# A change to a kernel

A Trainium2 kernel in raw Bass. Each change is traced through the code before it is run; then its result is given, and at the end why.

## The inputs

From the reference program:

~~~python
kernel_name = 'mk_xattn_ffn_d4_seqx_r8_d4c251'
~~~

The reference program's inputs, by name, type and shape:

~~~text
x: float32 [32, 64, 128]
ctx_768: float32 [32, 64, 96]
mask_BxS_bf1: bool [32, 64]
mask_BxS2_bf1: bool [32, 64]
L0_xattn_Wq: float32 [128, 128]
L0_xattn_bq: float32 [128]
L0_xattn_Wk: float32 [96, 128]
L0_xattn_bk: float32 [128]
L0_xattn_Wv: float32 [96, 128]
L0_xattn_bv: float32 [128]
L0_xattn_Wo: float32 [128, 128]
L0_xattn_bo: float32 [128]
L0_ffn_w1: float32 [512, 128]
L0_ffn_conv_w: float32 [512, 1, 3]
L0_ffn_conv_b: float32 [512]
L0_ffn_w2: float32 [128, 512]
L1_xattn_Wq: float32 [128, 128]
L1_xattn_Wk: float32 [96, 128]
L1_xattn_Wv: float32 [96, 128]
L1_xattn_W_film_in: float32 [128, 256]
L1_xattn_b_film_in: float32 [256]
L1_xattn_W_film_out: float32 [128, 256]
L1_xattn_b_film_out: float32 [256]
L1_xattn_g_norm_in: float32 [128]
L1_xattn_b_norm_in: float32 [128]
L1_xattn_g_norm_out: float32 [128]
L1_xattn_b_norm_out: float32 [128]
L1_xattn_g_ffn: float32 [128]
L1_xattn_b_ffn: float32 [128]
L1_xattn_W1: float32 [128, 512]
L1_xattn_b1: float32 [512]
L1_xattn_W2: float32 [512, 128]
L1_xattn_b2: float32 [128]
L1_xattn_log_dt: float32 [128]
L1_xattn_A_re: float32 [128, 64]
L1_xattn_A_im: float32 [128, 64]
L1_xattn_C_re: float32 [128, 64]
L1_xattn_C_im: float32 [128, 64]
L1_xattn_D_skip: float32 [128]
L1_xattn_mod_gate: float32 []
L1_ffn_gate_w: float32 [128, 8]
L1_ffn_w1: float32 [8, 128, 512]
L1_ffn_b1: float32 [8, 512]
L1_ffn_w2: float32 [8, 512, 128]
L1_ffn_b2: float32 [8, 128]
L2_xattn_W_d2v: float32 [128, 96]
L2_xattn_b_d2v: float32 [128]
L2_xattn_W_img: float32 [128, 128]
L2_xattn_b_img: float32 [128]
L2_xattn_W_txt: float32 [128, 128]
L2_xattn_b_txt: float32 [128]
L2_xattn_W_att0: float32 [64, 128]
L2_xattn_b_att0: float32 [64]
L2_xattn_W_att1: float32 [64, 128]
L2_xattn_b_att1: float32 [64]
L2_xattn_W_f1: float32 [512, 256]
L2_xattn_b_f1: float32 [512]
L2_xattn_W_f2: float32 [128, 512]
L2_xattn_b_f2: float32 [128]
L2_ffn_w_gate: int32 [384, 128]
L2_ffn_w_up: int32 [384, 128]
L2_ffn_w_down: int32 [128, 384]
L3_xattn_w_q: float32 [128, 1024]
L3_xattn_w_k: float32 [96, 1024]
L3_xattn_w_v: float32 [96, 1024]
L3_xattn_w_o: float32 [1024, 128]
L3_xattn_b_o: float32 [128]
L3_ffn_gate_w: float32 [512, 128]
L3_ffn_up_w: float32 [512, 128]
L3_ffn_down_w: float32 [128, 512]
L3_ffn_s_in: float32 [1]
L3_ffn_s_in_down: float32 [1]
~~~

## The kernel

This version passes the check below. Parts that the changes do not touch are left out, as marked.

~~~python
from contextlib import ExitStack
import concourse.bass as bass
from concourse import mybir
import numpy as np
F32 = mybir.dt.float32
BF16 = mybir.dt.bfloat16
I32 = mybir.dt.int32
U8 = mybir.dt.uint8
ALU = mybir.AluOpType
ACT = mybir.ActivationFunctionType
AX = mybir.AxisListType
P = 128
B, S, D, DC = 32, 64, 128, 96
N = B * S
NT = N // P
CH = 512
# ... lines 17 to 21 left out
    out, at = {}, 0
# ... lines 23 to 61 left out
        self.ctxT = self.sb("ctxT", [DC + 1, N])
# ... lines 63 to 65 left out
        self.ident = self.sb("identity", [P, P])
        self.ones = self.sb("ones", [P, P])
# ... lines 68 to 71 left out
        self.rows = self.sb("bias_rows", [1, NROWS])
        self.padded_kernel = self.sb("s4d_padded_kernel", [P, 2 * S])
# ... lines 74 to 93 left out
    def sb(self, name, shape, dt=F32):
        return self.ctx.enter_context(self.nc.sbuf_tensor(name, shape, dt))
    def sem(self, name):
        return self.ctx.enter_context(self.nc.semaphore(name))
    def w(self, pack, name, rows=P):
        a, b = PACKS[pack][0][name]
        return self.pack[pack][0:rows, a:b]
# ... lines 101 to 103 left out
class Scratch:
    def __init__(self, core, stage):
        self.core, self.stage, self.stack, self.sems = core, stage, ExitStack(), []
# ... lines 107 to 113 left out
    def sb(self, name, shape, dt=F32):
        return self.stack.enter_context(self.core.nc.sbuf_tensor(f"{self.stage}_{name}", shape, dt))
    def ps(self, name, shape, dt=F32):
        bank = 2048 // (2 if dt == BF16 else 4)
        n = int(np.prod(shape[1:]))
        flat = self.stack.enter_context(self.core.nc.psum_tensor(f"{self.stage}_{name}", [P, -(-n // bank) * bank], dt))
        view = flat[0:shape[0], 0:n]
        if len(shape) == 2:
            return view
        axes = "abcd"[:len(shape) - 1]
        return view.rearrange(f"p ({' '.join(axes)}) -> p {' '.join(axes)}", **dict(zip(axes, shape[1:])))
# ... lines 125 to 127 left out
    def sems_of(self, names):
        return [self.sem(n) for n in names.split()]
def has(i, ahead, n):
    return not isinstance(i, int) or 0 <= i + ahead < n
def peeled(eng, n, body, last=1):
# ... lines 133 to 137 left out
def wide(ap, shape):
    return ap.broadcast_to(shape)
# ... lines 140 to 185 left out
        sp.dma_start(tile[:], d["rows"][0, a:b].partition_broadcast(P)).then_inc(core.out_bias_loaded, 16)
# ... lines 187 to 195 left out
    for half in range(2):
        sp.dma_start(core.swapped_wo[half * S:(half + 1) * S], d["l3x"][(1 - half) * S:(2 - half) * S, a:b])\
            .then_inc(core.swapped_wo_loaded, 16)
class Named:
    def __init__(self, s, name):
        self.s, self.name = s, name
    def sb(self, name, *a):
        return self.s.sb(f"{self.name}_{name}", *a)
    def sem(self, name):
        return self.s.sem(f"{self.name}_{name}")
    def sems_of(self, names):
        return [self.sem(n) for n in names.split()]
class Normed:
    def __init__(self, core, s, tiles=TC, stream=None):
        self.stream, self.tiles = stream or core.stream, tiles
# ... lines 211 to 218 left out
class NormedOnScalar:
    def __init__(self, core, s, free, tiles=TC, stream=None):
        self.stream, self.tiles, self.free = stream or core.stream, tiles, free
# ... lines 222 to 224 left out
        self.minus_ready, self.xn_ready = s.sem("minus_mean_rstd_ready"), s.sem("xn_ready")
# ... lines 226 to 228 left out
    def on_scalar(self, act, c):
        x = self.stream
        if c == 0:
            act.wait_ge(self.minus_ready, 1)
        elif self.free is not None:
            act.wait_ge(self.free, c)
        for i in range(self.tiles):
            t = c * self.tiles + i
            last = act.activation(self.xn[:, i, :], x.data[:, t, :], ACT.Identity, bias=self.minus[:, t:t + 1],
                                  scale=x.rstd[:, t:t + 1])
        last.then_inc(self.xn_ready, 1)
STORE_STEPS = 4
class TileStore:
    def __init__(self, core, s, sem, stream=None, tiles=1):
        self.stream, self.sem, self.tiles = stream or core.stream, sem, tiles
# ... lines 244 to 263 left out
def token_rstd(core, s, stream=None):
# ... lines 265 to 276 left out
def stage_l0_xattn(core):
    nc = core.nc
    H, DH = 16, 8
    J = H // 2
    HG = H // 2
# ... lines 282 to 284 left out
    with Scratch(core, "l0x") as s:
# ... lines 286 to 288 left out
        qT = s.sb("qT", [P, P])
        kT = s.sb("kT", [P, P])
        groupmask = s.sb("groupmask", [P, HG])
        kspread = s.sb("kspread", [P, 2, HG, S])
        E = [s.sb(f"E{u}", [P, H, S]) for u in range(2)]
# ... lines 294 to 306 left out
        p_scores = s.ps("p_scores", [P, 2, HG, S])
        p_probsT = s.ps("p_probsT", [P, J, P])
        p_v = s.ps("p_v", [P, 2, J * DH])
# ... lines 310 to 322 left out
        with nc.Block() as block:
# ... lines 324 to 327 left out
            def _(pe):
# ... lines 329 to 338 left out
                def queries(t):
                    pe.wait_ge(kT_ready, t + 1)
                    pe.wait_ge(xnT_ready, t + 1)
                    pe.matmul(p_in[:, 1, :], w("Wq"), xnT[:], start=True, stop=True).then_inc(q_done, 1)
# ... lines 343 to 353 left out
                def values(t):
                    if t:
                        pe.wait_ge(v_ready, 2 * t)
                    for b in range(2):
                        for a in range(2):
                            last = pe.matmul(p_v[a * S:(a + 1) * S, b, :],
                                             core.ctxT[0:DC + 1, t * P + b * S:t * P + (b + 1) * S], wv[:, a, :],
                                             start=True, stop=True)
                    last.then_inc(v_done, 1)
# ... lines 363 to 461 left out
            def _(act):
# ... lines 463 to 474 left out
                def queries(t):
                    act.wait_ge(q_done, t + 1)
                    if t:
                        act.wait_ge(scores_done, t)
                    act.activation(qT[:], p_in[:, 1, :], ACT.Identity, bias=w("bq")).then_inc(qT_ready, 1)
# ... lines 480 to 484 left out
                def values(t):
                    act.wait_ge(v_done, t + 1)
                    if t:
                        act.wait_ge(pv_done, t)
                    for a in range(2):
                        rows = slice(a * S, (a + 1) * S)
                        act.copy(cells(t, rows)[:, :, :, a * DH:(a + 1) * DH],
                                 p_v[rows, :, :].rearrange("p b (j d) -> p b j d", d=DH)).then_inc(v_ready, 1)
                def probs(t):
# ... lines 494 to 520 left out
            def _(pool):
# ... lines 522 to 530 left out
                    last = pool.tensor_copy(groupmask[g * S:(g + 1) * S], w("headmask")[g * S:(g + 1) * S, g * HG:(g + 1) * HG])
                last.then_inc(mask_ready, 1)
                pool.wait_ge(mask_ready, 2)
                def spread(t):
                    pool.wait_ge(kT_ready, t + 1)
                    if t:
                        pool.wait_ge(scores_done, t)
                    for b in range(2):
                        pool.tensor_tensor(kspread[:, b, :, :], wide(kT[:, b * S:(b + 1) * S].unsqueeze(1), [P, HG, S]),
                                           wide(groupmask[:].unsqueeze(2), [P, HG, S]), ALU.mult).then_inc(kspread_ready, 1)
# ... lines 541 to 553 left out
class S4dKernel:
# ... lines 555 to 558 left out
        self.core = core
# ... lines 560 to 566 left out
        self.dt_ready, self.angle_ready, self.sines_ready, self.inv_ready, self.vector_steps, self.pool_steps = (
            s.sem(n) for n in ("dt_ready", "angle_ready", "sines_ready", "inv_ready", "vector_steps", "pool_steps"))
    def on_scalar(self, act):
        v = self.v
        act.wait_ge(self.core.pack_loaded["l1s"], 16)
        act.activation(self.dt[:], self.w("log_dt"), ACT.Exp).then_inc(self.dt_ready, 1)
        act.wait_ge(self.angle_ready, 1)
        act.activation(v["sin"], v["r"], ACT.Sin).then_inc(self.sines_ready, 1)
        act.activation(v["half"], v["r"], ACT.Sin, scale=0.5).then_inc(self.sines_ready, 1)
# ... lines 576 to 590 left out
    def on_gpsimd(self, pool):
# ... lines 592 to 594 left out
        def ts(out, a, s1, s2, op0, op1=ALU.bypass):
            st.done(pool.tensor_scalar(out, a, s1, s2, op0, op1))
# ... lines 597 to 658 left out
def stage_l0_ffn(core):
# ... lines 660 to 663 left out
    with Scratch(core, "l0f") as s:
# ... lines 665 to 689 left out
        (wabs_ready, wsum_done, wq_ready, pads_ready, xq_ready, x_turned, xqT_ready, deq1_ready,
         spread1_done, spread1_ready, h_done, hpad_ready, taps_ready, conv_done, g_ready, top_ready, top_turned,
         up2_ready, spread2_done, hq_ready, y_done, up_ready, raised_ready, peak2_ready, scaled, x_done, stats_ready,
         ints_ready, steps_sem) = s.sems_of(
# ... lines 694 to 699 left out
        with nc.Block() as block:
            @block.tensor
            def _(pe):
                pe.wait_ge(wabs_ready, 2)
                pe.matmul(p_y[:, 0, 0:2], core.ones[:], wabs[:], start=True, stop=True).then_inc(wsum_done, 1)
                pe.wait_ge(wq_ready, 2)
                def spread(out, column, done):
                    for i in range(TC):
                        last = pe.matmul(out[:, i, :], wide(column[:, i:i + 1], [P, P]), core.ident[:], start=True, stop=True)
                    last.then_inc(done, 1)
# ... lines 710 to 763 left out
            def _(dve):
                s4d.start_on_vector(dve)
                st = Steps(dve, steps_sem)
# ... lines 767 to 781 left out
                def quantized(c):
                    dve.wait_ge(norm.xn_ready, c + 1)
# ... lines 784 to 820 left out
                def hidden_quantized(c):
                    dve.wait_ge(spread2_done, c + 1)
                    gc = g[c % 2]
                    dve.tensor_tensor(gc[:], gc[:], wide(p_top[:].rearrange("p i n -> p (i n)").unsqueeze(1), [P, K, CH]), ALU.mult)\
# ... lines 825 to 851 left out
            def _(act):
                on_act_rstd(act)
                s4d.on_scalar(act)
# ... lines 855 to 864 left out
                def first(c):
                    act.wait_ge(x_turned, c + 1)
                    act.copy(xqT[:], p_x[:].rearrange("p i n -> p (i n)")).then_inc(xqT_ready, 1)
                    act.wait_ge(spread1_done, c + 1)
                    act.copy(spread1[:], p_spread[:].rearrange("p i n -> p (i n)")).then_inc(spread1_ready, 1)
# ... lines 870 to 874 left out
                norm.on_scalar(act, 0)
# ... lines 876 to 878 left out
                norm.on_scalar(act, 1)
                first(0)
                for c in range(NC):
# ... lines 882 to 887 left out
                    if c + 2 < NC:
                        norm.on_scalar(act, c + 2)
# ... lines 890 to 893 left out
            def _(pool):
# ... lines 895 to 898 left out
                pool.tensor_tensor(taps[:], wide(core.ident[:].unsqueeze(1), [P, K * 3, P]),
                                   wide(w("conv_w").unsqueeze(2), [P, K * 3, P]), ALU.mult).then_inc(taps_ready, 1)
                s4d.on_gpsimd(pool)
UNSEEN = -1e30
TAKEN = -3e38
def stage_l1_attention(core, film_ctxT, mod, film, toeplitz, lags):
    nc = core.nc
    H, DH, TOPK = 4, 32, 32
    ROUNDS = TOPK // 8
    SCALE = DH ** -0.5
    w = lambda name, rows=P: core.w("l1x", name, rows)
    with Scratch(core, "l1a") as s:
        on_act_rstd, on_dve_rstd = token_rstd(core, s)
        xn = s.sb("xn", [P, D])
# ... lines 913 to 939 stand in the diff
        def tiles(eng, body):
            for t in range(NT):
                body(t)
        with nc.Block() as block:
            @block.tensor
            def _(pe):
# ... lines 946 to 1003 stand in the diff
                film.on_tensor(pe, p_film, NT - 1)
            @block.vector
            def _(dve):
                on_dve_rstd(dve)
                st = Steps(dve, steps_sem)
                st.done(dve.tensor_tensor(var2[:], core.rstd[:], core.rstd[:], ALU.mult))
                dve.tensor_tensor(var2[:], var2[:], core.mv[:, :, 1], ALU.mult).then_inc(var2_ready, 1)
                dve.wait_ge(core.masks_loaded, 48)
                st.done(dve.tensor_scalar(unseen[:], core.kv_mask[:], -1.0, -UNSEEN, ALU.add, ALU.mult))
                dve.wait_ge(std2_ready, 1)
                st.done(dve.reciprocal(rstd2[:], std2[:]))
                st.done(dve.tensor_tensor(rstd2[:], rstd2[:], core.rstd[:], ALU.mult))
                for out, rstd in ((minus, core.rstd), (minus2, rstd2)):
                    dve.scalar_tensor_tensor(out[:], core.mv[:, :, 0], -1.0, rstd[:], ALU.mult, ALU.mult).then_inc(minus_ready, 1)
                film.columns_on_vector(dve)
                PRE, PER = st.n, 2 * ROUNDS
                def film_context(t):
                    dve.wait_ge(c_done, t + 1)
                    dve.scalar_tensor_tensor(film_ctxT[:, bass.ts(t, P)], p_c[:], 1.0 / H, core.text_mask[:, bass.ts(t, P)],
                                             ALU.mult, ALU.mult).then_inc(c_ready, 1)
                def body(t):
                    st = Steps(dve, steps_sem, t * PER + PRE)
                    dve.wait_ge(scores_done, t + 1)
                    if has(t, -1):
                        dve.wait_ge(shifted, t)
                    dve.tensor_tensor(score[:], p_scores[:], wide(unseen[:, t, :].unsqueeze(1), [P, H, S]), ALU.add)\
                        .then_inc(score_ready, 1)
                    dve.wait_ge(score_ready, t + 1)
                    for r in range(ROUNDS):
                        src = left if r else score
                        for h in range(H):
                            last = dve.max(best[:, r, h, :], src[:, h, :])
                        if r == 0:
                            last.then_inc(best_ready, 1)
                            dve.wait_ge(best_ready, t + 1)
                        else:
                            st.done(last)
                        for h in range(H):
# ... lines 1042 to 1050 stand in the diff
                    st.done(dve.tensor_reduce(total[:], E[:], AX.X, ALU.add))
# ... lines 1052 to 1057 stand in the diff
                on_act_rstd(act)
                act.wait_ge(var2_ready, 1)
                act.activation(std2[:], var2[:], ACT.Sqrt, bias=core.eps[:, 0:1]).then_inc(std2_ready, 1)
                def normed(t):
                    act.activation(xn[:], core.x[:, t, :], ACT.Identity, bias=minus[:, t:t + 1], scale=core.rstd[:, t:t + 1])\
                        .then_inc(xn_ready, 1)
# ... lines 1064 to 1120 stand in the diff
                        pool.wait_ge(A_turned, t)
                    pool.tensor_tensor(probs[:], E[:], wide(inv[:].unsqueeze(2), [P, H, S]), ALU.mult).then_inc(probs_ready, 1)
                def body(t):
                    if has(t, -1):
                        normalize(t - 1)
# ... lines 1126 to 1143 stand in the diff
            @block.sync
            def _(sp):
                toeplitz.on_sync(sp, lags)
class Film:
    def __init__(self, core, sb, sem, film_ctxT, mod, room):
        self.core, self.film_ctxT, self.mod = core, film_ctxT, mod
        self.w = lambda name: core.w("l1x", name)
        self.columns = sb("film_columns", [P, 6])
        self.diagonals, self.by_token = room[:, 0:4, :], room[:, 4:6, :]
        self.spread = sb("film_spread", [P, 6, P])
        self.weights = sb("film_weights", [P, 2, D])
        self.weights_out = sb("film_weights_out", [P, 2, D])
        (self.columns_ready, self.diagonals_ready, self.spread_done, self.spread_ready, self.weights_ready, self.normed_twice,
         self.film_done, self.by_token_ready, self.modulated) = (
            sem("film_" + n) for n in ("columns_ready diagonals_ready spread_done spread_ready weights_ready normed_twice "
                                       "film_done by_token_ready modulated").split())
    def columns_on_vector(self, dve):
        core, w, c = self.core, self.w, self.columns
# ... lines 1162 to 1168 left out
    def diagonals_on_gpsimd(self, pool):
        w, ident = self.w, self.core.ident
        pool.wait_ge(self.columns_ready, 6)
        pool.tensor_tensor(self.diagonals, wide(ident[:].unsqueeze(1), [P, 4, P]),
                           wide(self.columns[:, 2:6].unsqueeze(2), [P, 4, P]), ALU.mult).then_inc(self.diagonals_ready, 1)
        for n, name in enumerate(("g_in", "b_in")):
            pool.tensor_tensor(self.weights_out[:, n, :], ident[:], wide(w(name), [P, P]), ALU.mult).then_inc(self.diagonals_ready, 1)
    def weights_on_gpsimd(self, pool):
        w, gate = self.w, self.core.w("l1s", "gate")
        pool.wait_ge(self.spread_ready, 2)
        pool.tensor_tensor(self.weights[:], wide(w("film_in")[:, 0:D].unsqueeze(1), [P, 2, D]), self.spread[:, 4:6, :], ALU.mult)\
            .then_inc(self.weights_ready, 1)
        pool.wait_ge(self.weights_ready, 1)
        pool.tensor_tensor(self.weights[:, 1, :], self.weights[:, 1, :], w("film_in")[:, D:2 * D], ALU.add).then_inc(self.weights_ready, 1)
        pool.wait_ge(self.weights_ready, 2)
        pool.tensor_scalar(self.weights[:], self.weights[:], gate, None, ALU.mult).then_inc(self.weights_ready, 1)
        pool.tensor_scalar(self.weights_out[:].rearrange("p n d -> p (n d)"), w("film_out"), gate, None, ALU.mult)\
# ... lines 1186 to 1212 stand in the diff
        pool.tensor_tensor(f, f, self.spread[:, 2:4, :], ALU.add).then_inc(self.modulated, 1)
        pool.wait_ge(self.normed_twice, t + 1)
        pool.wait_ge(self.modulated, 3 * t + 1)
        pool.tensor_tensor(mod[:, t, :], mod[:, t, :], f[:, 0, :], ALU.mult).then_inc(self.modulated, 1)
        pool.wait_ge(self.modulated, 3 * t + 2)
        pool.tensor_tensor(mod[:, t, :], mod[:, t, :], f[:, 1, :], ALU.add).then_inc(self.modulated, 1)
class Toeplitz:
    GROUPS = 4
    def __init__(self, core, sb, sem):
        self.matrix = sb("toeplitz", [P, S, D])
        self.lags = core.nc.dram_tensor("s4d_lags", (2 * S, D), F32, kind="Internal").ap()
        self.turned, self.lags_ready, self.lags_written = (sem("toeplitz_" + n) for n in ("turned", "lags_ready", "lags_written"))
        self.loaded = [sem(f"toeplitz_loaded{g}") for g in range(self.GROUPS)]
    def on_sync(self, sp, lags):
        sp.wait_ge(self.lags_ready, 1)
        sp.dma_start(self.lags, lags).then_inc(self.lags_written, 16)
        sp.wait_ge(self.lags_written, 16)
        for m in range(S):
            src = self.lags[S - m:2 * S - m, :].rearrange("n d -> (n d)").partition_broadcast(2)
            sp.dma_start(self.matrix[m:P:S].rearrange("p n d -> p (n d)"), src).then_inc(self.loaded[m % self.GROUPS], 16)
def stage_l1_mix(core, film, toeplitz, text):
    nc = core.nc
    BLOCK = D // NC
    with Scratch(core, "l1m") as s:
# ... lines 1237 to 1241 left out
        p_film = s.ps("p_film", [P, 2, TC, 2 * D])
        minus_ready, film_done, out_ready, z_ready, z_offset, conv_done, scaled_ready, stored, stats_ready = s.sems_of(
            "minus_ready film_done out_ready z_ready z_offset conv_done scaled_ready stored stats_ready")
        with nc.Block() as block:
            @block.tensor
            def _(pe):
                def film_out(c):
                    if c >= 2:
                        pe.wait_ge(out_ready, 2 * (c - 1))
                    for i in range(TC):
                        t = c * TC + i
                        last = pe.matmul(p_film[:, c % 2, i, :], film.film_ctxT[:, t * P:(t + 1) * P],
                                         film.weights_out[:].rearrange("p n d -> p (n d)"), start=True, stop=True)
                    last.then_inc(film_done, 1)
                def convolved(b):
                    for d in range(b * BLOCK, (b + 1) * BLOCK):
                        for half in range(2):
                            rows = slice(half * S, (half + 1) * S)
                            last = pe.matmul(p_y[rows, d, :], toeplitz.matrix[rows, :, d], film.mod[rows, :, d], start=True, stop=True)
# ... lines 1261 to 1263 left out
                for loaded in toeplitz.loaded:
                    pe.wait_ge(loaded, 16 * S // toeplitz.GROUPS)
# ... lines 1266 to 1270 left out
            def _(act):
                act.wait_ge(minus_ready, 1)
# ... lines 1273 to 1277 left out
            def _(pool):
                for c in range(NC):
                    at = slice(c * TC, (c + 1) * TC)
                    pool.wait_ge(z_ready, c + 1)
                    pool.tensor_tensor(z[:, at, :], z[:, at, :], wide(film.spread[:, 1, :].unsqueeze(1), [P, TC, D]), ALU.add)\
                        .then_inc(z_offset, 1)
            @block.vector
            def _(dve):
                dve.scalar_tensor_tensor(minus[:], core.mv[:, :, 0], -1.0, core.rstd[:], ALU.mult, ALU.mult).then_inc(minus_ready, 1)
                for c in range(NC):
                    at = slice(c * TC, (c + 1) * TC)
                    dve.wait_ge(film_done, c + 1)
                    dve.tensor_tensor(scale_out[:, at, :], p_film[:, c % 2, :, 0:D], wide(film.spread[:, 0, :].unsqueeze(1), [P, TC, D]),
                                      ALU.add).then_inc(out_ready, 1)
                    dve.wait_ge(z_offset, c + 1)
                    dve.tensor_tensor(z[:, at, :], z[:, at, :], p_film[:, c % 2, :, D:2 * D], ALU.add).then_inc(out_ready, 1)
                for b in range(NC):
                    ds = slice(b * BLOCK, (b + 1) * BLOCK)
# ... lines 1296 to 1310 left out
def stage_l1_ffn(core, text, moe):
# ... lines 1312 to 1314 left out
    with Scratch(core, "l1f") as s:
# ... lines 1316 to 1322 left out
        xn_ready, x_turned, hT_ready, h_done, g_ready, y_done, stored = s.sems_of(
            "xn_ready x_turned hT_ready h_done g_ready y_done stored")
        store = TileStore(core, s, stored, text, TC)
        moe.tables(s)
        level2 = TernaryWeights(core, s, s.ps("bank", [P, CH]))
        with nc.Block() as block:
# ... lines 1329 to 1336 left out
            def _(pe):
                pe.wait_ge(core.rows_loaded, 16)
                moe.on_tensor(pe)
                def turn(c):
                    pe.wait_ge(xn_ready, c + 1)
                    for i in range(TC):
                        last = pe.transpose(p_x[:, i, :], norm.xn[:, i, :], core.ident[:])
# ... lines 1344 to 1380 left out
            def _(dve):
                on_dve_rstd(dve)
                def body(c):
                    if has(c, 1, NC):
                        dve.wait_ge(x_turned, c + 1)
                        norm(dve, c + 1).then_inc(xn_ready, 1)
# ... lines 1387 to 1390 left out
                norm(dve, 0).then_inc(xn_ready, 1)
# ... lines 1392 to 1394 left out
    with Scratch(core, "l1o") as s:
# ... lines 1396 to 1400 left out
        rows_done, rows_ready, xn_ready, xb_ready, scaled_ready, stored = s.sems_of(
            "rows_done rows_ready xn_ready xb_ready scaled_ready stored")
        store = TileStore(core, s, stored, tiles=TC)
        with nc.Block() as block:
# ... lines 1405 to 1412 left out
            def _(pool):
                def chunk(c):
# ... lines 1415 to 1418 left out
                    pool.wait_ge(xn_ready, c + 1)
                    pool.tensor_tensor(scaled[:], norm.xn[:], wide(gain[:].unsqueeze(1), [P, TC, D]), ALU.mult).then_inc(scaled_ready, 1)
# ... lines 1421 to 1425 left out
            def _(dve):
# ... lines 1427 to 1430 left out
                def body(c):
                    dve.wait_ge(xb_ready, c + 1)
                    dve.wait_ge(scaled_ready, c + 1)
                    if has(c, 1, NC):
                        norm(dve, c + 1).then_inc(xn_ready, 1)
                    store(dve, c, lambda out: dve.tensor_tensor(out, xb[:], scaled[:], ALU.add))
                norm(dve, 0).then_inc(xn_ready, 1)
                peeled(dve, NC, body)
def stage_l1_xattn(core, moe):
    nc = core.nc
    with ExitStack() as stack:
        sb = lambda name, shape: stack.enter_context(nc.sbuf_tensor(f"l1_{name}", shape, F32))
        text = Stream(sb, "text")
        with ExitStack() as inner:
            held = lambda name, shape: inner.enter_context(nc.sbuf_tensor(f"l1_{name}", shape, F32))
            film_ctxT, mod = held("film_ctxT", [P, N]), held("mod", [P, NT, D])
            film, toeplitz = Film(core, held, core.sem, film_ctxT, mod, text.data[:, 0:6, :]), Toeplitz(core, held, core.sem)
# ... lines 1448 to 1450 left out
class Dispatch:
# ... lines 1452 to 1455 left out
        self.core, self.E = core, E
        self.lower, self.before = sb("lower", [P, P]), sb("before", [P, NT, E])
        self.same, self.incl, self.base = sb("same", [P, E]), sb("incl", [E, E]), sb("base", [E, NT, E])
# ... lines 1459 to 1464 left out
    def tables(self, s):
        self.p_count = s.ps("p_count", [P, 41])
        self.blank = s.sb("blank", [P, self.TILES, self.WIDTH])
        self.same_ready, self.blanked, self.drawn, self.counted, self.read = s.sems_of("same_ready blanked drawn counted read")
    def on_gpsimd(self, pool):
        core, E = self.core, self.E
        pool.memset(self.blank[:], 0.0).then_inc(self.blanked, 1)
        above = dict(fill=0.0, base=0, channel_multiplier=-1, compare_op=ALU.is_gt)
        pool.affine_select(out=self.lower[:], in_=core.ones[:], pattern=[[1, P]], **above).then_inc(self.drawn, 1)
# ... lines 1474 to 1478 left out
    def on_tensor(self, pe):
        core = self.core
        pe.wait_ge(self.drawn, 1)
        pe.matmul(self.p_count[:, 0:40], core.ones[:], self.lower[:, 0:40], start=True, stop=True)
        pe.matmul(self.p_count[:, 40:41], self.lower[:], core.ones[:, 0:1], start=True, stop=True).then_inc(self.counted, 1)
    def on_vector(self, dve):
        core, E = self.core, self.E
# ... lines 1486 to 1504 left out
def stage_l1_experts(core, moe, images):
    nc = core.nc
    E, K, J = 8, 4, moe.TILES
# ... lines 1508 to 1511 left out
    with ExitStack() as stack:
        def kept(name, shape, dt=F32):
            return stack.enter_context(nc.sbuf_tensor(f"l1g_{name}", shape, dt))
        rows = kept("rows", [P, NT, 2, moe.WIDTH])
# ... lines 1516 to 1644 left out
        with Scratch(core, "l1gb") as s:
# ... lines 1646 to 1654 left out
            p_c = p_x[0][0:E, :].rearrange("p (i n) -> p i n", n=P)
# ... lines 1656 to 1668 left out
            with nc.Block() as block:
                @block.sync
                def _(sp):
                    def weights(j):
# ... lines 1673 to 1771 left out
                def _(act):
                    def weights(c):
# ... lines 1774 to 1838 left out
class TernaryWeights:
    def __init__(self, core, s, bank):
        self.core, self.bank, s = core, bank, Named(s, "ternary")
        self.w = lambda name: core.w("l2x", name)
        self.sums, self.over, self.under = (s.sb(n, [P, 7]) for n in ("sums", "over", "under"))
        self.negative = s.sb("negative", [P, 1024])
        self.sums_ready, self.sums_done, self.sums_read, self.rows_done, self.steps = (
            s.sem(n) for n in ("sums_ready", "sums_done", "sums_read", "rows_done", "steps"))
    def on_tensor(self, pe, slot):
        core = self.core
        if slot == 1:
            pe.wait_ge(self.sums_ready, 7)
            pe.matmul(self.bank[:, 0:7], core.ones[:], self.sums[:], start=True, stop=True).then_inc(self.sums_done, 1)
        if slot == 2:
            pe.wait_ge(self.sums_read, 1)
            for a, name in enumerate(("l2_att0", "l2_att1", "l2_f2")):
                last = pe.matmul(self.bank[:, a * D:(a + 1) * D], core.ones_row[:], core.row(name), start=True, stop=True)
            last.then_inc(self.rows_done, 1)
# ... lines 1857 to 1863 left out
        core = self.core
# ... lines 1865 to 1891 left out
class GlobalScale:
    def __init__(self, core, s, bank=None, peaks=None):
        self.core = core
        self.peaks = s.sb("peaks", [P, P]) if peaks is None else peaks
        self.one = s.sb("peak", [1, 1])
        bank = s.ps("p_peaks", [P, CH]) if bank is None else bank
        self.p_row, self.p_all = bank[:, 0:P], bank[:, P:P + 1]
        self.peaks_ready, self.row_done, self.one_ready, self.all_done = s.sems_of("peaks_ready row_done one_ready all_done")
    def on_tensor(self, pe, n):
        core = self.core
        pe.wait_ge(self.peaks_ready, n + 1)
        pe.transpose(self.p_row[:], self.peaks[:], core.ident[:]).then_inc(self.row_done, 1)
        pe.wait_ge(self.one_ready, n + 1)
        pe.matmul(self.p_all[:], core.ones_row[:], self.one[:], start=True, stop=True).then_inc(self.all_done, 1)
# ... lines 1906 to 1911 left out
class Images:
    def __init__(self, core, sb):
        self.core = core
# ... lines 1915 to 1929 left out
    def on_tensor(self, pe, part):
        wq = self.core.ternary
        if part == 0:
            self.gs.on_tensor(pe, 0)
            pe.wait_ge(self.ctxq_ready, 1)
            for c in range(2):
                pe.matmul(self.p_mm[c][:], wq[D2V][0:DC, :], self.ctxq[0:DC, c * CH:(c + 1) * CH], start=True, stop=True)\
                    .then_inc(self.vis_done, 1)
            for c in range(2, NC):
                pe.wait_ge(self.vis_ready, c - 1)
                pe.matmul(self.p_mm[c % 2][:], wq[D2V][0:DC, :], self.ctxq[0:DC, c * CH:(c + 1) * CH], start=True, stop=True)\
                    .then_inc(self.vis_done, 1)
        if part == 1:
            self.gs.on_tensor(pe, 1)
            pe.wait_ge(self.visq_ready, 1)
            pe.wait_ge(self.vis_ready, NC)
            for c in range(NC):
                if c >= 2:
                    pe.wait_ge(self.img_ready, c - 1)
                pe.matmul(self.p_mm[c % 2][:], wq[IMG][:], self.visq[:, c * CH:(c + 1) * CH], start=True, stop=True)\
                    .then_inc(self.img_done, 1)
        if part == 2:
            self.gs.on_tensor(pe, 2)
    def on_scalar(self, act, part):
        which, done, ready, out, bias = ((("vis", self.vis_done, self.vis_ready, self.vis, "b_d2v"),
                                          ("img", self.img_done, self.img_ready, self.img, "b_img"))[part])
        act.wait_ge(self.deq_ready, part + 1)
        if part == 1:
            act.wait_ge(self.visq_ready, 1)
        for c in range(NC):
            act.wait_ge(done, c + 1)
            act.activation(out[:, c * CH:(c + 1) * CH], self.p_mm[c % 2][:], ACT.Identity, bias=self.w(bias),
                           scale=self.deq[which][:, 0:1]).then_inc(ready, 1)
# ... lines 1963 to 1966 left out
        core, gs, wmean, deq = self.core, self.gs, self.core.ternary_mean, self.deq
# ... lines 1968 to 1998 left out
def stage_l2_xattn(core, images):
    nc = core.nc
    w = lambda name, rows=P: core.w("l2x", name, rows)
    with ExitStack() as stack:
# ... lines 2003 to 2012 left out
        with Scratch(core, "l2a") as s:
# ... lines 2014 to 2020 left out
            steps_sem, xn_ready, k_done, k_ready, xq_ready, x_turned, xqT_ready, zeroed = s.sems_of(
# ... lines 2022 to 2084 left out
        with Scratch(core, "l2b") as s:
# ... lines 2086 to 2088 left out
            E = [s.sb(f"E{u}", [P, TC, 2, S]) for u in range(PAIR)]
# ... lines 2090 to 2098 left out
            def steps(body):
# ... lines 2100 to 2208 left out
        with Scratch(core, "l2c") as s:
# ... lines 2210 to 2217 left out
            steps_sem, zeroed, fq_ready, deq_ready, h_done, h_ready, hr_ready, hq_ready, xb_ready, y_done, stored = s.sems_of(
# ... lines 2219 to 2301 left out
def stage_l2_ffn(core):
    nc = core.nc
    F, K = 384, 3
    with Scratch(core, "l2f") as s:
# ... lines 2306 to 2312 left out
        w_ready, xn_ready, x_turned, xnT_ready, gate_done, g_ready, up_done, h_ready, y_done, stored = s.sems_of(
# ... lines 2314 to 2377 left out
def stage_l3_xattn(core):
    nc = core.nc
    H, DH = 16, 64
    J = H // 2
# ... lines 2382 to 2384 left out
    with Scratch(core, "l3x") as s:
        on_act_rstd, on_dve_rstd = token_rstd(core, s)
        xn, xnT = s.sb("xn", [P, D]), s.sb("xnT", [P, P])
        qT = s.sb("qT", [P, J, P])
        kT = [s.sb(f"kT{u}", [P, J, P]) for u in range(2)]
# ... lines 2390 to 2408 left out
        with nc.Block() as block:
            @block.tensor
            def _(pe):
# ... lines 2412 to 2425 left out
                def queries(t):
                    pe.wait_ge(xnT_ready, t + 1)
                    for half in range(2):
                        pe.wait_ge(kT_ready, 2 * t + 1 + half)
                        for j in range(half * HALF, (half + 1) * HALF):
                            last = pe.matmul(p_qk[:, j, :], w("Wq")[:, j * P:(j + 1) * P], xnT[:], start=True, stop=True)
                        last.then_inc(q_done, 1)
# ... lines 2433 to 2443 left out
                def values(t):
                    if t:
                        pe.wait_ge(oT_ready, t)
                    for b in range(2):
                        for a in range(2):
                            last = pe.matmul(p_o[a * S:(a + 1) * S, b, :, :], core.ctxT[0:DC, t * P + b * S:t * P + (b + 1) * S],
                                             wv[:, a, :], start=True, stop=True)
                    last.then_inc(v_done, 1)
# ... lines 2452 to 2461 left out
                def heads(t):
                    pe.wait_ge(v_ready, t + 1)
                    pe.wait_ge(PT_ready, 2 * t + 2)
                    for j in range(J):
                        for b in range(2):
                            for a in range(2):
                                rows, half = slice(a * S, (a + 1) * S), a ^ b
# ... lines 2469 to 2500 left out
            def _(act):
# ... lines 2502 to 2512 left out
                def queries(t):
                    if t:
                        act.wait_ge(s_done, t)
                    for half in range(2):
                        js = slice(half * HALF, (half + 1) * HALF)
                        act.wait_ge(q_done, 2 * t + 1 + half)
                        act.copy(qT[:, js, :], p_qk[:, js, :]).then_inc(qT_ready, 1)
# ... lines 2520 to 2522 left out
                def values(t):
                    act.wait_ge(v_done, t + 1)
                    if t:
                        act.wait_ge(pv_done, t)
                    act.copy(v[:], p_o[:]).then_inc(v_ready, 1)
                def probs(t):
# ... lines 2529 to 2564 left out
            def _(dve):
# ... lines 2566 to 2587 left out
                def probs(t):
# ... lines 2589 to 2676 left out
class Fp4Weights:
# ... lines 2678 to 2680 left out
        self.core, self.bank, s = core, bank, Named(s, "fp4w")
# ... lines 2682 to 2686 left out
        self.row, self.tmp = s.sb("row", [3, P]), s.sb("tmp", [P, 3])
# ... lines 2688 to 2694 left out
    def on_tensor(self, pe, slot):
        core = self.core
        if slot == 1:
            pe.wait_ge(self.peaks_ready, 3)
            pe.transpose(self.bank[:, 0:P], self.peaks[:], core.ident[:]).then_inc(self.peak_done, 1)
        if slot == 2:
            pe.wait_ge(self.row_ready, 1)
            pe.matmul(self.bank[:, 0:3], self.row[:], core.ident[0:3, 0:3], start=True, stop=True).then_inc(self.all_done, 1)
# ... lines 2703 to 2708 left out
        core, NAMES, sw, alpha = self.core, self.NAMES, self.core.fp4_scale, self.core.fp4_alpha
# ... lines 2710 to 2754 left out
        self.steps, self.split_done, self.added, self.rounded = (
            s.sem(f"{name}_{x}") for x in ("steps", "split_done", "added", "rounded"))
# ... lines 2757 to 2782 left out
        for at in self.pieces:
            pool.tensor_tensor(self.a[:, at], self.a[:, at], self.big[:, at], ALU.add).then_inc(self.added, 1)
        for n, at in enumerate(self.pieces):
# ... lines 2786 to 2965 left out
        core = Core(nc, ctx, dram)
# ... lines 2967 to 2993 left out
def lay_out(inputs):
    i = {name: np.asarray(a) for name, a in inputs.items()}
    of = lambda layer: (lambda name: i[f"{layer}_{name}"])
    packs = {}
    m = of("L0_xattn")
    rows = [even_odd(m("bv")[None], 8), m("bo")[None]]
# ... lines 3000 to 3044 left out
~~~

## The check

Each version is built for the chip and then run in the instruction-level simulator with its race detector on. The run must end, and the outputs must be finite and agree with the reference within bounds. A version can fail by a data race, a semaphore race, a deadlock, NaN or inf, wrong values, a read of memory that it has not written, or a refusal by the build. The simulator fills memory that was never written with NaN and refuses most reads of bytes that still belong to an earlier tile. The race detector takes semaphore waits and drains, with what follows from them, as order. Queue order serves between TensorE's matmuls and transposes, except in the row-tile case below; on another engine it does not order a compute instruction's write after an earlier compute instruction's read, whatever the distance. It also counts as data races, when nothing orders them, two engines on one PSUM bank and 32-partition quadrant, reads included; two matmuls from different row tiles of one tiling mode into one bank and quadrant; and two Pool instructions in which different Q7 cores both read or both write the same 16 partitions, the cores being counted from each operand's start partition. A wait on an engine's compute instruction covers its earlier compute instructions. Most reads of SBUF or PSUM bytes last written under another tensor's name are refused, padding included.

## Change 1, to the kernel above

~~~diff
--- before.py
+++ after.py
@@ -913,27 +913,24 @@
         rstd2, std2, var2 = s.sb("rstd2", [P, NT]), s.sb("std2", [P, NT]), s.sb("var2", [P, NT])
         unseen = s.sb("unseen", [P, NT, S])
         xnT, qT, kT = s.sb("xnT", [P, P]), s.sb("qT", [P, P]), s.sb("kT", [P, P])
-        kspread = s.sb("kspread", [P, 2, H, S])
-        ctile = s.sb("ctile", [DC, P])
-        v = s.sb("v", [S, 2, D])
+        v = s.sb("v", [P, D])
         score, left, E, probs = (s.sb(n, [P, H, S]) for n in ("score", "left", "E", "probs"))
         best = s.sb("best", [P, ROUNDS, H, 8])
         total, inv = s.sb("total", [P, H]), s.sb("inv", [P, H])
-        AT = s.sb("AT", [S, P])
+        AT = s.sb("AT", [P, S])
         minus, minus2 = s.sb("minus", [P, NT]), s.sb("minus2", [P, NT])
         p_front = s.ps("p_front", [P, 4, P])
-        p_k = s.ps("p_k", [P, P])
-        p_scores = s.ps("p_scores", [P, H, S])
-        p_v = s.ps("p_v", [S, 2, D])
-        p_at = s.ps("p_at", [S, P])
+        p_scores = s.ps("p_scores", [P, H, CH])[:, :, 0:S]
+        p_weigh = s.ps("p_weigh", [P, D + S])
+        p_v, p_at = p_weigh[:, 0:D], p_weigh[:, D:D + S]
         p_c = s.ps("p_c", [P, P])
-        p_film = s.ps("p_film", [P, 2, CH])
-        (var2_ready, std2_ready, xn_ready, xn_turned, xnT_ready, q_done, k_done, qT_ready, kT_ready, kspread_ready,
+        p_film = s.ps("p_film", [P, CH])
+        (var2_ready, std2_ready, xn_ready, xn_turned, xnT_ready, q_done, qT_ready, kT_ready,
          scores_done, score_ready, best_ready, shifted, exp_done, taken_ready, inv_ready, probs_ready, minus_ready, A_turned, AT_ready,
-         ctile_ready, v_done, v_ready, c_done, c_ready, steps_sem) = s.sems_of(
-            "var2_ready std2_ready xn_ready xn_turned xnT_ready q_done k_done qT_ready kT_ready kspread_ready "
+         v_ready, c_done, c_ready, steps_sem) = s.sems_of(
+            "var2_ready std2_ready xn_ready xn_turned xnT_ready q_done qT_ready kT_ready "
             "scores_done score_ready best_ready shifted exp_done taken_ready inv_ready probs_ready minus_ready A_turned AT_ready "
-            "ctile_ready v_done v_ready c_done c_ready steps")
+            "v_ready c_done c_ready steps")
         film.c_ready = c_ready
         def has(t, ahead):
             return not isinstance(t, int) or 0 <= t + ahead < NT
@@ -946,58 +943,61 @@
                 pe.wait_ge(core.pack_loaded["l1x"], 16)
                 def keys_input(t):
                     if has(t, -1):
-                        pe.wait_ge(kT_ready, t)
-                    pe.matmul(p_k[:], w("Wk", DC), core.ctxT[0:DC, bass.ts(t, P)], start=True, stop=True).then_inc(k_done, 1)
+                        pe.wait_ge(qT_ready, t)
+                    pe.matmul(p_front[:, 1, :], w("Wk", DC), core.ctxT[0:DC, bass.ts(t, P)], start=True, stop=True)
                     pe.wait_ge(xn_ready, t + 1)
-                    if has(t, -1):
-                        pe.wait_ge(qT_ready, t)
                     pe.transpose(p_front[:, 0, :], xn[:], core.ident[:]).then_inc(xn_turned, 1)
                 def queries_scores(t):
+                    pe.wait_ge(kT_ready, t + 1)
                     pe.wait_ge(xnT_ready, t + 1)
                     pe.matmul(p_front[:, 2, :], w("Wq"), xnT[:], start=True, stop=True).then_inc(q_done, 1)
                     if has(t, -1):
                         pe.wait_ge(score_ready, t)
                     pe.wait_ge(qT_ready, t + 1)
-                    pe.wait_ge(kspread_ready, 2 * t + 2)
                     for b in range(2):
-                        last = pe.matmul(p_scores[b * S:(b + 1) * S, :, :], qT[:, b * S:(b + 1) * S], kspread[:, b, :, :],
-                                         start=True, stop=True)
+                        of = slice(b * S, (b + 1) * S)
+                        for h in range(H):
+                            rows = slice(h * DH, (h + 1) * DH)
+                            last = pe.matmul(p_scores[of, h, :], qT[rows, of], kT[rows, of], start=True, stop=True)
                     last.then_inc(scores_done, 1)
                 def values(t):
-                    pe.wait_ge(ctile_ready, t + 1)
-                    for b in range(2):
-                        last = pe.matmul(p_v[:, b, :], ctile[:, b * S:(b + 1) * S], w("Wv", DC), start=True, stop=True)
-                    last.then_inc(v_done, 1)
+                    if has(t, -1):
+                        pe.wait_ge(AT_ready, t)
+                        pe.wait_ge(v_ready, t)
+                    pe.matmul(p_v, core.ctxT[0:DC, bass.ts(t, P)], w("Wv", DC), start=True, stop=True)
                 def weigh(t):
                     pe.wait_ge(probs_ready, t + 1)
                     for h in range(H):
-                        last = pe.matmul(p_at[:], probs[:, h, :], core.ident[:], start=(h == 0), stop=(h == H - 1))
+                        for b in range(2):
+                            of = slice(b * S, (b + 1) * S)
+                            last = pe.matmul(p_at[of, :], probs[of, h, :], core.ident[of, of], start=(h == 0), stop=(h == H - 1),
+                                             skip_group_check=True)
                     last.then_inc(A_turned, 1)
                     if has(t, -1):
                         pe.wait_ge(c_ready, t)
                     pe.wait_ge(AT_ready, t + 1)
                     pe.wait_ge(v_ready, t + 1)
                     for b in range(2):
-                        last = pe.matmul(p_c[:, b * S:(b + 1) * S], v[:, b, :], AT[:, b * S:(b + 1) * S], start=True, stop=True)
+                        of = slice(b * S, (b + 1) * S)
+                        last = pe.matmul(p_c[:, of], v[of, :], AT[of, :], start=True, stop=True)
                     last.then_inc(c_done, 1)
                 def body(t):
                     if has(t, 1):
                         keys_input(t + 1)
-                    if has(t, -1):
-                        values(t - 1)
-                    if has(t, 1):
                         queries_scores(t + 1)
-                    if has(t, -1):
-                        weigh(t - 1)
                     if t == 0:
                         pe.wait_ge(toeplitz.lags_ready, 1)
                         film.spread_on_tensor(pe, p_film)
-                    if has(t, -2):
-                        film.on_tensor(pe, p_film, t - 2)
-                pe.transpose(p_film[:, 1, 0:D], core.padded_kernel[:], core.ident[:]).then_inc(toeplitz.turned, 1)
+                    if has(t, -3):
+                        film.on_tensor(pe, p_film, t - 3)
+                    if has(t, -1):
+                        values(t - 1)
+                        weigh(t - 1)
+                pe.transpose(p_film[:, 0:D], core.padded_kernel[:], core.ident[:]).then_inc(toeplitz.turned, 1)
                 keys_input(0)
                 queries_scores(0)
                 tiles(pe, body)
+                film.on_tensor(pe, p_film, NT - 3)
                 values(NT - 1)
                 film.on_tensor(pe, p_film, NT - 2)
                 weigh(NT - 1)
@@ -1042,9 +1042,9 @@
                             last = dve.match_replace(left[:, h, :], best[:, r, h, :], src[:, h, :], TAKEN)
                         if r < ROUNDS - 1:
                             st.done(last)
+                        if r == 1 and has(t, -2):
+                            film_context(t - 2)
                     last.then_inc(taken_ready, 1)
-                    if has(t, -1):
-                        film_context(t - 1)
                     dve.wait_ge(exp_done, t + 1)
                     dve.wait_ge(taken_ready, t + 1)
                     st.done(dve.scalar_tensor_tensor(E[:], left[:], TAKEN, E[:], ALU.is_equal, ALU.mult))
@@ -1052,6 +1052,7 @@
                     assert st.n == PER
                     dve.reciprocal(inv[:], total[:]).then_inc(inv_ready, 1)
                 tiles(dve, body)
+                film_context(NT - 2)
                 film_context(NT - 1)
             @block.scalar
             def _(act):
@@ -1064,57 +1065,46 @@
                     act.activation(mod[:, t, :], core.x[:, t, :], ACT.Identity, bias=minus2[:, t:t + 1], scale=rstd2[:, t:t + 1])\
                         .then_inc(film.normed_twice, 1)
                 def keys_input(t):
-                    act.wait_ge(k_done, t + 1)
-                    act.copy(kT[:], p_k[:]).then_inc(kT_ready, 1)
                     act.wait_ge(xn_turned, t + 1)
+                    if has(t, -1):
+                        act.wait_ge(scores_done, t)
+                    act.copy(kT[:], p_front[:, 1, :]).then_inc(kT_ready, 1)
                     act.copy(xnT[:], p_front[:, 0, :]).then_inc(xnT_ready, 1)
                 def queries(t):
                     act.wait_ge(q_done, t + 1)
                     act.copy(qT[:], p_front[:, 2, :]).then_inc(qT_ready, 1)
-                def values(t):
-                    act.wait_ge(v_done, t + 1)
-                    act.copy(v[:], p_v[:]).then_inc(v_ready, 1)
-                def mean_probs(t):
+                def weighing(t):
                     act.wait_ge(A_turned, t + 1)
-                    act.copy(AT[:], p_at[:]).then_inc(AT_ready, 1)
+                    act.copy(AT[:], p_at).then_inc(AT_ready, 1)
+                    act.copy(v[:], p_v).then_inc(v_ready, 1)
                 def body(t):
                     if has(t, 1):
                         keys_input(t + 1)
+                        queries(t + 1)
                     if has(t, 2):
                         normed(t + 2)
-                    if has(t, -1):
-                        values(t - 1)
-                    if has(t, 1):
-                        queries(t + 1)
                     act.wait_ge(shifted, t + 1)
                     act.activation(E[:], E[:], ACT.Exp, scale=SCALE).then_inc(exp_done, 1)
-                    if has(t, -1):
-                        mean_probs(t - 1)
                     if t == 0:
                         film.spread_on_scalar(act, p_film)
-                    if has(t, -2):
-                        film.on_scalar(act, p_film, t - 2)
+                    if has(t, -3):
+                        film.on_scalar(act, p_film, t - 3)
+                    if has(t, -1):
+                        weighing(t - 1)
                 act.wait_ge(minus_ready, 2)
                 normed(0)
                 keys_input(0)
                 normed(1)
                 queries(0)
                 act.wait_ge(toeplitz.turned, 1)
-                act.copy(lags, p_film[:, 1, 0:D]).then_inc(toeplitz.lags_ready, 1)
+                act.copy(lags, p_film[:, 0:D]).then_inc(toeplitz.lags_ready, 1)
                 tiles(act, body)
-                values(NT - 1)
+                film.on_scalar(act, p_film, NT - 3)
                 film.on_scalar(act, p_film, NT - 2)
-                mean_probs(NT - 1)
+                weighing(NT - 1)
                 film.on_scalar(act, p_film, NT - 1)
             @block.gpsimd
             def _(pool):
-                def spread(t):
-                    pool.wait_ge(kT_ready, t + 1)
-                    if has(t, -1):
-                        pool.wait_ge(scores_done, t)
-                    for b in range(2):
-                        pool.tensor_tensor(kspread[:, b, :, :], wide(kT[:, b * S:(b + 1) * S].unsqueeze(1), [P, H, S]),
-                                           wide(w("headmask").unsqueeze(2), [P, H, S]), ALU.mult).then_inc(kspread_ready, 1)
                 def normalize(t):
                     pool.wait_ge(inv_ready, t + 1)
                     if has(t, -1):
@@ -1126,18 +1116,13 @@
                         pool.wait_ge(probs_ready, t)
                     pool.wait_ge(best_ready, t + 1)
                     pool.tensor_tensor(E[:], score[:], wide(best[:, 0, :, 0:1], [P, H, S]), ALU.subtract).then_inc(shifted, 1)
-                    if has(t, 1):
-                        spread(t + 1)
-                    if has(t, -1):
-                        pool.wait_ge(v_done, t)
-                    pool.tensor_copy(ctile[:], core.ctxT[0:DC, bass.ts(t, P)]).then_inc(ctile_ready, 1)
                     if t == 1:
                         film.weights_on_gpsimd(pool)
-                    if has(t, -2):
-                        film.modulate_on_gpsimd(pool, t - 2)
-                spread(0)
+                    if has(t, -3):
+                        film.modulate_on_gpsimd(pool, t - 3)
                 film.diagonals_on_gpsimd(pool)
                 tiles(pool, body)
+                film.modulate_on_gpsimd(pool, NT - 3)
                 normalize(NT - 1)
                 film.modulate_on_gpsimd(pool, NT - 2)
                 film.modulate_on_gpsimd(pool, NT - 1)
@@ -1186,27 +1171,28 @@
             .then_inc(self.weights_ready, 1)
     def spread_on_tensor(self, pe, p_film):
         pe.wait_ge(self.diagonals_ready, 3)
-        pe.matmul(p_film[:, 0, :], self.core.ones[:], self.diagonals.rearrange("p n d -> p (n d)"), start=True, stop=True)\
+        pe.matmul(p_film[:], self.core.ones[:], self.diagonals.rearrange("p n d -> p (n d)"), start=True, stop=True)\
             .then_inc(self.spread_done, 1)
-        pe.matmul(p_film[:, 1, 0:2 * D], self.core.ones[:], self.weights_out[:].rearrange("p n d -> p (n d)"), start=True, stop=True)\
+        pe.wait_ge(self.spread_ready, 1)
+        pe.matmul(p_film[:, 0:2 * D], self.core.ones[:], self.weights_out[:].rearrange("p n d -> p (n d)"), start=True, stop=True)\
             .then_inc(self.spread_done, 1)
     def spread_on_scalar(self, act, p_film):
         for half, (a, b) in enumerate(((0, 4), (4, 6))):
             act.wait_ge(self.spread_done, half + 1)
-            act.copy(self.spread[:, a:b, :].rearrange("p n d -> p (n d)"), p_film[:, half, 0:(b - a) * D]).then_inc(self.spread_ready, 1)
+            act.copy(self.spread[:, a:b, :].rearrange("p n d -> p (n d)"), p_film[:, 0:(b - a) * D]).then_inc(self.spread_ready, 1)
     def on_tensor(self, pe, p_film, t):
         if t == 0:
             pe.wait_ge(self.weights_ready, 4)
-        if t >= 2:
-            pe.wait_ge(self.by_token_ready, t - 1)
+        if t:
+            pe.wait_ge(self.by_token_ready, t)
         pe.wait_ge(self.c_ready, t + 1)
-        pe.matmul(p_film[:, t % 2, 0:2 * D], self.film_ctxT[:, t * P:(t + 1) * P], self.weights[:].rearrange("p n d -> p (n d)"),
+        pe.matmul(p_film[:, 0:2 * D], self.film_ctxT[:, t * P:(t + 1) * P], self.weights[:].rearrange("p n d -> p (n d)"),
                   start=True, stop=True).then_inc(self.film_done, 1)
     def on_scalar(self, act, p_film, t):
         if t:
             act.wait_ge(self.modulated, 3 * t)
         act.wait_ge(self.film_done, t + 1)
-        act.copy(self.by_token.rearrange("p n d -> p (n d)"), p_film[:, t % 2, 0:2 * D]).then_inc(self.by_token_ready, 1)
+        act.copy(self.by_token.rearrange("p n d -> p (n d)"), p_film[:, 0:2 * D]).then_inc(self.by_token_ready, 1)
     def modulate_on_gpsimd(self, pool, t):
         mod, f = self.mod, self.by_token
         pool.wait_ge(self.by_token_ready, t + 1)
~~~

### Trace

1. Hunks in order.
- Allocation: `kspread`, `ctile`, `p_k` go. `v` is [128,128], `AT` [128,64]. `p_scores` is [128,4,512] cut to 64 columns. `p_v` and `p_at` share `p_weigh`. `p_film` is one bank. Semaphores `k_done`, `kspread_ready`, `ctile_ready`, `v_done` go.
- TensorE: keys go to `p_front[:, 1, :]`; scores per (b, h) with K=32; values in one matmul; `p_at` and `p_c` per half with K=64; film lags by three tiles.
- VectorE: `film_context(t - 2)` moves inside round 1, with a tail call for NT-2.
- ScalarE: `kT` is copied from `p_front`; `weighing` copies `AT`, then `v`.
- GpSimd: `spread` and the `ctile` copy go; film lags by three.
- `Film`: single-bank `p_film`, new waits on `spread_ready` and `by_token_ready`.

2. PSUM space. `ps` rounds up to 512 fp32. `p_front` 512 is 1 bank, `p_scores` 2048 is 4, `p_weigh` 192 is 1, `p_c` 1, `p_film` 1. The total is 8 of 8 banks, an exact fit. SBUF loses `kspread` and `ctile`.

3. `p_front`, one bank shared by TensorE and ScalarE. Tile t: TensorE waits `qT_ready >= t` (ScalarE's last read of the bank for tile t-1), writes keys, then the transpose increments `xn_turned`. ScalarE waits `xn_turned >= t+1`, which covers the earlier keys matmul, and copies `kT` and `xnT`. The query matmul waits `kT_ready` and `xnT_ready >= t+1`; the `qT` copy waits `q_done`. For t=0, 1 and 15 the bank alternates between the engines without overlap. The overwrite of `kT` and `qT` after the scores of tile t-1 is closed by `act.wait_ge(scores_done, t)`. The overwrite of `xn` in `normed(t + 2)` follows `q_done >= t+2`, which covers the transpose of tile t+1.

4. Score matmuls. `qT[rows, of]` and `kT[rows, of]` start at partitions 0, 32, 64, 96 for h = 0..3, so each head is its own row tile. The output `p_scores[of, h, :]` starts at partition 0 or 64, at column 512h, so head h owns bank h of the tensor. Could two row tiles meet in one bank? Head h always uses row tile h, so b=0 and b=1 in bank h come from the same row tile, on partitions 0-63 and 64-127. The padding to `CH` is what separates them. The Trainium skill, TensorE: Matmul & The Clock Gate, lists 0/32/64/96 as the tile positions, so partition 96 is legal. `scores_done` sits on the last matmul; VectorE reads after `scores_done >= t+1`, and the next tile waits `score_ready >= t+1`. Whether the layout of `Wq` and `Wk` puts head h on rows 32h..32h+31 is decided in lines left out.

5. `p_weigh`. `values(t)` waits `AT_ready >= t` and `v_ready >= t`, both ScalarE reads of tile t-1, then writes columns 0-127 on all partitions. `ctxT[0:DC, ...]` is [96,128] and `Wv` [96,128]. In `weigh`, the order is (h0,b0), (h0,b1), (h1,b0), and so on. b=0 reads partitions 0-63 and writes `p_at[0:64]`, quadrants 0 and 1; b=1 reads 64-127 and writes quadrants 2 and 3. These are different row tiles in one bank but in different quadrants, which the check allows. Does the second `start=True` spoil the first group? The Trainium skill, PSUM — Partial Sum Buffer, states that the first matmul of a group clears the written-bits, not the data, only on the quadrants it writes. So b=1 leaves b=0's bits, and `p_v`'s data survives. ScalarE reads both after `A_turned >= t+1`, which covers the `p_v` matmul.

6. `p_c`. The new lines:
`last = pe.matmul(p_c[:, of], v[of, :], AT[of, :], start=True, stop=True)` for b = 0, 1, with `last.then_inc(c_done, 1)` after the loop.
For b=0 the operands are `v[0:64, :]` [64,128] and `AT[0:64, :]` [64,64], a row tile starting at partition 0; the output is `p_c[0:128, 0:64]`. For b=1 the operands are `v[64:128, :]` and `AT[64:128, :]`, a row tile starting at partition 64; the output is `p_c[0:128, 64:128]`. `p_c` is `s.ps("p_c", [P, P])`, a single bank, and both outputs span all four quadrants. Before the change both matmuls read `v[:, b, :]` and `AT[:, ...]` from partitions 0-63, one row tile. Is there an order between the two now? The waits on `c_ready`, `AT_ready` and `v_ready` all stand before the loop; nothing stands between the two matmuls, and the first increments nothing. Both have K=64, M=128, one tiling mode. Queue order does not serve across row tiles, and the PSUM page of step 5 says different row tiles may not access one bank at once, whatever the columns. Two matmuls from different row tiles write one bank and quadrant unordered, first in `weigh(0)` inside TensorE's `body(1)`.

7. Is `weigh(0)` reached? TensorE `body(0)` runs keys and scores for tile 1, needing `score_ready >= 1` from VectorE `body(0)`, which needs only `scores_done >= 1`. It then waits `lags_ready >= 1`, given by ScalarE before its loop, and `diagonals_ready >= 3` from GpSimd. The second spread matmul waits `spread_ready >= 1`; ScalarE gives it in `body(0)` after `shifted >= 1`, which needs `best_ready >= 1`. `weigh(0)` needs `probs_ready >= 1` from `normalize(0)`, after `inv_ready >= 1` at the end of VectorE `body(0)`. `AT_ready >= 1` comes from `weighing(0)` in ScalarE `body(1)`, after `shifted >= 2`, which needs VectorE `body(1)` round 0. No wait among these depends on `c_done`, so the pair in step 6 executes.

8. Film and remaining counts. `film.on_tensor(0)` in `body(3)` waits `weights_ready >= 4`, which follows `spread_ready >= 2`, closing the last spread read of `p_film`. Tile t waits `by_token_ready >= t`. `c_ready >= t+1` comes from VectorE `body(t+2)`, needing `c_done >= t+1` from TensorE `body(t+1)`. `weigh(t)` in `body(t+1)` waits `c_ready >= t` from VectorE `body(t+1)` round 1, which needs only scores of tile t+1, already issued. Tails: `film_context` covers 0..13 in the loop, then 14 and 15; film covers 0..12, then 13, 14, 15 on all three engines. `values(15)` waits `AT_ready >= 15` from ScalarE `body(15)`. The counts close.

9. Forecast. The banks fit exactly and the waits form no cycle. The row-tiled score and `p_at` matmuls are separated by bank or by quadrant. The two `p_c` matmuls are not: row tiles at partitions 0 and 64 write the same bank and quadrants with only queue order between them, on every schedule, from tile 0 on. The run is expected to stop there with a PSUM bank conflict reported as a data race.

Verdict before the run: it fails with a data race (chance of passing: 10 in 100).

### Result

The version failed with a data race.

~~~text
PsumBankConflict: PSUM bank conflict (core 0): PE WRITE(l1a_p_c) and the earlier PE WRITE(l1a_p_c) both use PSUM bank 6, partitions 0-31, and nothing orders them: the earlier instruction is PE instruction #943 and engine PE is only synchronized with PE instructions through #942. PSUM collision: two Tensor Engine matmuls from different row tiles (stationary operands at SBUF partitions 0 and 64, tiling mode 64x128) write the same PSUM bank quadrant (partitions 0-127 and 0-127) without ordering. The PE array runs different row tiles of one tiling mode concurrently; on trn2 this is NRT error 1004 (PSUM_COLLISION) at 4 or more fp32 columns per matmul and silently wrong sums at 1-2 columns.
Prior Instruction I-2871 :  PE Matmult wait:S[l1a_v_ready]>=1 out=[dt.float32@l1a_p_c_set:[[512, 128], [1, 64]]] in=[dt.float32@l1a_AT_set:[[64, 64], [1, 64]], dt.float32@l1a_v_set:[[128, 64], [1, 128]]] start_tensor_calc=True stop_tensor_calc=True tile_size=(64, 128) tile_position=(0, 0) 
Current Instruction I-2872 :  PE Matmult out=[dt.float32@l1a_p_c_set+64:[[512, 128], [1, 64]]] in=[dt.float32@l1a_AT_set+4096:[[64, 64], [1, 64]], dt.float32@l1a_v_set+8192:[[128, 64], [1, 128]]] start_tensor_calc=True stop_tensor_calc=True tile_size=(64, 128) tile_position=(64, 0)  update:S[l1a_c_done]++1
~~~

## Trying a fix

Step 6 found this fault: I-2871 at `tile_position=(0, 0)` and I-2872 at `(64, 0)` are the `p_c` halves in bank 6. The repair can order them by a completion wait; all eight banks are taken, so a second bank would cost more.

~~~diff
--- before.py
+++ after.py
@@ -980,6 +980,7 @@
                     for b in range(2):
                         of = slice(b * S, (b + 1) * S)
-                        last = pe.matmul(p_c[:, of], v[of, :], AT[of, :], start=True, stop=True)
-                    last.then_inc(c_done, 1)
+                        if b:
+                            pe.wait_ge(c_done, 2 * t + 1)
+                        pe.matmul(p_c[:, of], v[of, :], AT[of, :], start=True, stop=True).then_inc(c_done, 1)
                 def body(t):
                     if has(t, 1):
@@ -1019,5 +1020,5 @@
                 PRE, PER = st.n, 2 * ROUNDS
                 def film_context(t):
-                    dve.wait_ge(c_done, t + 1)
+                    dve.wait_ge(c_done, 2 * t + 2)
                     dve.scalar_tensor_tensor(film_ctxT[:, bass.ts(t, P)], p_c[:], 1.0 / H, core.text_mask[:, bass.ts(t, P)],
                                              ALU.mult, ALU.mult).then_inc(c_ready, 1)
~~~

Each half now increments `c_done`, and the second waits for `2 * t + 1`, so the first has completed. `film_context` must then wait for `2 * t + 2`; a missed reader would pass too early, but that is the only printed one. The next tile's increments follow `c_ready`, so the counts stay unambiguous. The remaining risk is a fault after `weigh(0)` that the stop hid; the film lag and tail counts appear to close. Chance of passing: 88 in 100.

The patched version passed the check.

The pass bears out that completion order between the two halves is enough; the patched version was not run on a chip. The patch cures the fault: the second `p_c` matmul starts only after the first has completed, and `film_context` waits for both. It gives up the overlap of those two matmuls and nothing else of the change. A separate semaphore for the first half would serve too, and leave `c_done` at one count per tile. The two hunks were tested only together.

## Why change 1 failed

The rule comes from the message and from the Trainium skill, PSUM — Partial Sum Buffer: different row tiles of one tiling mode may not write one bank and quadrant at once, whatever the columns. Before the change, `v[:, b, :]` and `AT[:, b * S:(b + 1) * S]` both started at partition 0, one row tile, so queue order sufficed.

The fault is one that a chip can meet: page and message both give error 1004 from 4 fp32 columns up, and these matmuls write 64 (this kernel on a chip: not run).

The trace in hindsight. Step 6 decided it, and it holds. The message's bank number fits step 2's count of 1 + 4 + 1 banks ahead of `p_c`, and its wait on `v_ready` confirms tile 0, as step 7 argued. Step 4 left the head layout of `Wq` and `Wk` to left-out lines; the patched version keeps those score matmuls and agrees with the reference, which settles the layout for this check. It also keeps the `p_at` pairs of step 5 and the waits and tails of step 8, except that `c_done` now counts two per tile, so the checker accepts them. Step 8's "needs only scores of tile t+1" is too narrow: that round also stands behind the wait on `shifted`, and its `film_context` waits for `c_done`. Both come from tiles before t+1, so the counts still close. The trace named no second fault, and the patched run showed none.

To carry over. When a change moves the operands of matmuls that no wait separates to different start partitions, list each one's row tile, tiling mode, PSUM bank and output quadrants. Different row tiles of one tiling mode that would meet in one bank and quadrant need separate banks, separate quadrants, or an order between them by a semaphore wait or a drain; disjoint columns do not separate them.
